# A change to a kernel

A Trainium2 kernel in Tile. Each change is traced through the code before it is run; then its result is given, and at the end why.

## The reference

~~~python
import numpy as np
import jax
import jax.numpy as jnp
def _softmax(x, axis=-1):
    return jax.nn.softmax(x, axis=axis)
def _gelu(x):
    return jax.nn.gelu(x, approximate=True)
def _silu(x):
    return jax.nn.silu(x)
def _sigmoid(x):
    return jax.nn.sigmoid(x)
def _layernorm(x, axis=-1, eps=1e-05):
    m = jnp.mean(x, axis=axis, keepdims=True)
    v = jnp.var(x, axis=axis, keepdims=True)
    return (x - m) / jnp.sqrt(v + eps)
def _scatter_add(tgt, idx, src, axis=0):
    return tgt.at[idx].add(src)
def _segment_sum(src, seg, n):
    return jax.ops.segment_sum(src, seg, n)
kernel_name = 'mk_adaln_d1_jaxref_r4_b07c2d'
def setup_inputs(seed: int=0):
    np.random.seed(seed)
    _w = jnp.asarray
    def _L0_attn_setup():
        import jax, jax.numpy as jnp
        import numpy as np
        B, P, D = (8, 256, 256)
        H, N = (16, 64)
        key = jax.random.key(seed)
        k1, k2, k3 = jax.random.split(key, 3)
        inputs = jax.random.normal(k1, (B, P, D), dtype=jnp.float32)
        w_qkv = jax.random.normal(k2, (H, 3, D, N), dtype=jnp.float32) * 0.05
        w_o = jax.random.normal(k3, (N * H, D), dtype=jnp.float32) * 0.05
        return {'inputs': inputs, 'w_qkv': w_qkv, 'w_o': w_o}
    _L0_attn_in = _L0_attn_setup()
    def _L0_ffn_setup():
        import jax, jax.numpy as jnp
        import numpy as np
        B, S, HID, DFF, E, K = (4, 512, 256, 1024, 8, 512)
        key = jax.random.key(seed)
        ks = jax.random.split(key, 4)
        sc_h = 1.0 / np.sqrt(HID)
        sc_f = 1.0 / np.sqrt(DFF)
        return {'x': jax.random.normal(ks[0], (B, S, HID), jnp.float32), 'router_w': jax.random.normal(ks[1], (HID, E), jnp.float32) * sc_h, 'router_b': jnp.zeros((E,), jnp.float32), 'w1': jax.random.normal(ks[2], (E, HID, DFF), jnp.float32) * sc_h, 'b1': jnp.zeros((E, DFF), jnp.float32), 'w2': jax.random.normal(ks[3], (E, DFF, HID), jnp.float32) * sc_f, 'b2': jnp.zeros((E, HID), jnp.float32)}
    _L0_ffn_in = _L0_ffn_setup()
    _L0_c = _w((lambda *s: np.random.randn(*s).astype(np.float32) * 0.05)(8, 256))
    _L0_wmod = _w((lambda *s: np.random.randn(*s).astype(np.float32) * 0.05)(256, 6 * 256) * 256 ** (-0.5))
    _d = {'L0_attn_inputs': _L0_attn_in['inputs'], 'L0_attn_w_qkv': _L0_attn_in['w_qkv'], 'L0_attn_w_o': _L0_attn_in['w_o'], 'L0_ffn_router_w': _L0_ffn_in['router_w'], 'L0_ffn_router_b': _L0_ffn_in['router_b'], 'L0_ffn_w1': _L0_ffn_in['w1'], 'L0_ffn_b1': _L0_ffn_in['b1'], 'L0_ffn_w2': _L0_ffn_in['w2'], 'L0_ffn_b2': _L0_ffn_in['b2'], 'L0_c': _L0_c, 'L0_wmod': _L0_wmod}
    _x0 = _d['L0_attn_inputs']
    _d['L0_attn_inputs'] = jax.random.normal(jax.random.fold_in(jax.random.key(seed), 1), (8, 1024, 256), dtype=_x0.dtype)
    del _x0
    return _d
def reference(L0_attn_inputs, L0_attn_w_qkv, L0_attn_w_o, L0_ffn_router_w, L0_ffn_router_b, L0_ffn_w1, L0_ffn_b1, L0_ffn_w2, L0_ffn_b2, L0_c, L0_wmod):
    def _L0_attn_ref(inputs, w_qkv, w_o):
        import jax, jax.numpy as jnp
        import numpy as np
        B, P, D = (8, 256, 256)
        H, N = (16, 64)
        proj = jnp.einsum('bpv,havn->bhapn', inputs, w_qkv)
        q = proj[:, :, 0]
        k = proj[:, :, 1]
        v = proj[:, :, 2]
        head_dim = q.shape[-1]
        scale = 1.0 / jnp.sqrt(jnp.asarray(head_dim, dtype=jnp.float32))
        scores = jnp.einsum('bhqn,bhkn->bhqk', q, k) * scale
        attn = jax.nn.softmax(scores, axis=-1)
        out = jnp.einsum('bhqk,bhkn->bhqn', attn, v)
        b, h, p, n = out.shape
        concat = out.transpose(0, 2, 1, 3).reshape(b, p, h * n)
        return jnp.einsum('bpi,ij->bpj', concat, w_o)
    def _L0_ffn_ref(x, router_w, router_b, w1, b1, w2, b2):
        import jax, jax.numpy as jnp
        import numpy as np
        B, S, HID, DFF, E, K = (4, 512, 256, 1024, 8, 512)
        b, s, h = x.shape
        xf = x.reshape(-1, h)
        logits = xf @ router_w + router_b
        scores = jax.nn.softmax(logits, axis=-1)
        G, idx = jax.lax.top_k(scores.T, K)
        toks = xf[idx]
        h1 = jax.nn.relu(jnp.einsum('ekh,ehf->ekf', toks, w1) + b1[:, None, :])
        eo = jnp.einsum('ekf,efh->ekh', h1, w2) + b2[:, None, :]
        contrib = (eo * G[..., None]).reshape(-1, h)
        y = jnp.zeros_like(xf).at[idx.reshape(-1)].add(contrib)
        return y.reshape(b, s, h)
    x = L0_attn_inputs
    mod = (_silu(L0_c) @ L0_wmod).reshape(L0_c.shape[0], 6, 1, -1)
    sa, ca, ga, sb, cb, gb = (mod[:, 0], mod[:, 1], mod[:, 2], mod[:, 3], mod[:, 4], mod[:, 5])
    ga = (2 * (ga >= 0) - 1) * jnp.maximum(jnp.abs(ga), 0.25)
    gb = (2 * (gb >= 0) - 1) * jnp.maximum(jnp.abs(gb), 0.25)
    h = _layernorm(x, axis=-1) * (1 + ca) + sa
    x = x + ga * _L0_attn_ref(h, L0_attn_w_qkv, L0_attn_w_o)
    h = _layernorm(x, axis=-1) * (1 + cb) + sb
    x = x + gb * _L0_ffn_ref(h, L0_ffn_router_w, L0_ffn_router_b, L0_ffn_w1, L0_ffn_b1, L0_ffn_w2, L0_ffn_b2)
    return x
_drawn_inputs = setup_inputs
def setup_inputs(seed=0):
    import zlib
    import numpy as np
    out = dict(_drawn_inputs(seed))
    spreads = {'L0_ffn_router_b': (0.0, 2.0), 'L0_ffn_b1': (0.0, 2.0), 'L0_ffn_b2': (0.0, 2.0)}
    factors = {'L0_attn_w_qkv': 3.036, 'L0_attn_w_o': 3.014}
    for name, (base, spread) in spreads.items():
        noise = np.random.default_rng([zlib.crc32(name.encode()), seed]).standard_normal(out[name].shape)
        drawn = base * np.exp(spread * noise) if base else spread * noise
        out[name] = jnp.asarray(drawn.astype(out[name].dtype))
    for name, factor in factors.items():
        out[name] = (out[name] * factor).astype(out[name].dtype)
    return out
~~~

## The kernel

This version passes the check below. Parts that the changes do not touch are left out, as marked.

~~~python
from contextlib import ExitStack
import concourse.bass as bass
import concourse.tile as tile
from concourse import mybir
from concourse._compat import with_exitstack
from concourse.masks import make_identity, make_upper_triangular
F32 = mybir.dt.float32
BF16 = mybir.dt.bfloat16
F16 = mybir.dt.float16
I32 = mybir.dt.int32
U16 = mybir.dt.uint16
AF = mybir.ActivationFunctionType
ALU = mybir.AluOpType
AX = mybir.AxisListType
PSUM = bass.MemoryType.PSUM
DRAM = bass.MemoryType.DRAM
P = 128
# ... lines 18 to 34 left out
):
    nc = tc.nc
    B, S, D = x.shape
    H, _, _, N = w_qkv.shape
    E, _, F = w1.shape
# ... lines 40 to 44 left out
    QB = 512
    FC = F // P
    KT = K // P
# ... lines 48 to 50 left out
    const = ctx.enter_context(tc.tile_pool(name="const", bufs=1))
# ... lines 52 to 54 left out
    ones = const.tile([P, P], F32, name="ones")
    nc.gpsimd.memset(ones, 1.0)
# ... lines 57 to 59 left out
    rb = const.tile([P, E], F32, name="rb")
    three = const.tile([P, P], BF16, name="three")
    nc.vector.memset(three, 0.0)
    for j in range(2):
        nc.vector.memset(three[j * N : j * N + 3, :], 1.0)
# ... lines 65 to 83 left out
    def keep_on(dst, n):
        for _ in range(n):
            nc.tensor.matmul(
                dst, three, three.unsqueeze(1).to_broadcast([P, 4, P]), start=True, stop=True
            )
    def rstd_of(pool, mv, n, name, eng=nc.gpsimd):
# ... lines 90 to 92 left out
        nc.gpsimd.tensor_tensor(rs, ve, mhalf[:, :1].to_broadcast([P, n]), ALU.pow)
# ... lines 94 to 101 left out
    NSU = B * NP * 2
    PB = 16
    QH = QB // 2
# ... lines 105 to 107 left out
    work = attn.enter_context(tc.tile_pool(name="work", bufs=2))
    small = attn.enter_context(tc.tile_pool(name="small", bufs=4))
    ps_s = attn.enter_context(tc.tile_pool(name="ps_s", bufs=2, space=PSUM))
    ps_b = attn.enter_context(tc.tile_pool(name="ps_b", bufs=1, space=PSUM))
    ps_av = attn.enter_context(tc.tile_pool(name="ps_av", bufs=1, space=PSUM))
    ps_m = attn.enter_context(tc.tile_pool(name="ps_m", bufs=1, space=PSUM))
# ... lines 114 to 138 left out
    for i in range(NT // 2):
        t = work.tile([P, 2, D], F32, tag="p", name=f"x_first{i}", bufs=PB)
        x_first.append(t)
# ... lines 142 to 152 left out
    def late_loads():
# ... lines 154 to 159 left out
        nc.sync.dma_start(rb, router_b.rearrange("(o e) -> o e", o=1).to_broadcast([P, E]))
# ... lines 161 to 163 left out
    def mod_silu():
        pt = ps_m.tile([P, KC, B], F32, tag="mm", name="pt")
# ... lines 166 to 171 left out
    def mod_columns():
# ... lines 173 to 180 left out
        nc.scalar.activation(modT[:, KC:, :], pm[:, KC:, :], AF.Identity, bias=ones[:, :1])
    def mod_rows(i):
        if i == 0:
            mod_row.append(work.tile([B, 4 * D], F32, tag="rb", name="mrow", bufs=1))
        mrow = mod_row[0]
        pr = bank([B, 2 * D], f"pr{i}")
        for k in range(KC):
            nc.tensor.matmul(
                pr, sT[:, k, :], wm[1 + i][:, k, :], start=(k == 0), stop=(k == KC - 1)
            )
        mod_row.append(pr)
    def mod_copy(i):
        nc.scalar.copy(mod_row[0][:, 2 * i * D : (2 * i + 2) * D], mod_row.pop())
# ... lines 194 to 197 left out
    def gate_side(i, j):
# ... lines 199 to 202 left out
        sizes.append(side)
    def gate_size(i, j):
        g = mod_row[0][:, i * D : (i + 1) * D]
        op, bound = ((ALU.max, 0.25), (ALU.min, -0.25))[j]
        size = small.tile([B, D], F32, tag="at", name=f"size{i}_{j}", bufs=2)
        nc.gpsimd.tensor_scalar(size, g, bound, 1.0, op0=op, op1=ALU.mult)
        nc.gpsimd.tensor_mul(size, size, sizes.pop())
        sizes.append(size)
    def gate_add(i):
        g = mod_row[0][:, i * D : (i + 1) * D]
        nc.gpsimd.tensor_add(g, sizes.pop(0), sizes.pop(0))
    def search_consts(k):
        pool = nc.gpsimd
        if k == 0:
            t = small.tile([P, E, NCT], F32, tag="at", name="whole", bufs=2)
# ... lines 218 to 232 left out
        pool.tensor_copy(
            mine_of[:, : ND * E].rearrange("p (k e) -> p k e", e=E),
            own.unsqueeze(1).to_broadcast([P, ND, E]),
# ... lines 236 to 241 left out
    tops, turned, rows_of, less, probs, sums, avs = {}, {}, {}, {}, {}, {}, {}
    oT_d = [dram.tile([NP, P, S], F32, name=f"oT_d{b}") for b in range(B)]
    steps = {}
    def at(g, where, f, *args):
        steps.setdefault((g, where), []).append((f, args))
    def run(g, where):
        for f, args in steps.pop((g, where), ()):
            f(*args)
    ln_x = {}
    early = [(ps_s, "s")] * 2 + [(ps_m, "mm"), (ps_av, "av")] + [
        (ps_b, "less"), (ps_m, "mm"), (ps_av, "av")
    ] * 3 + [(ps_m, "mm"), (ps_av, "av"), (ps_av, "av")]
    def bank(shape, name):
        pool, tag = early.pop(0) if early else (ps_m, "mm")
        return pool.tile(shape, F32, tag=tag, name=name)
# ... lines 257 to 275 left out
    def ln_out(b, t):
        if t == 0:
            hTs[b] = work.tile([P, KC, S], F32, tag="hT", name=f"hT{b}")
        xt = ln_x.pop((b, t))[0]
# ... lines 280 to 305 left out
    def half_turns(srcs, name):
        pt = ps_s.tile([P, 2, QB], F32, tag="s", name=name)
# ... lines 308 to 356 left out
    def scores_mm(u, c):
        b, p, h = unit(u)
        qt, kt = qks[b, p, 0], qks[b, p, 1]
        ps = ps_s.tile([P, 2, QB], F32, tag="s", name=f"s{u}_{c}")
        n = P if c < NT // 2 else N
        for k in range(0, P, n):
            for j in range(2):
                r = slice(j * N, (j + 1) * N)
                nc.tensor.matmul(
                    ps[k : k + n, j, :], kt[r, c * P + k : c * P + k + n],
                    qt[r, h * QB : (h + 1) * QB], start=True, stop=True,
                )
        return ps
    def scores_out(u, c, ps):
        probs[u, c] = work.tile([P, 2, QB], F32, tag="p", name=f"p{u}_{c}", bufs=PB)
        nc.scalar.copy(probs[u, c], ps)
    def scores_max(u, c, ps):
        if c == 0:
            return
        if c == 1:
            tops[u] = work.tile([P, 2, QB], F32, tag="top", name=f"top{u}", bufs=1)
        nc.vector.tensor_tensor(tops[u], probs[u, 0] if c == 1 else tops[u], ps, ALU.max)
    def max_turn(u):
        top = tops.pop(u)
        turned[u] = ps_b.tile([P, 2, 8, N], F32, tag="less", name=f"tt{u}")
# ... lines 382 to 388 left out
    def split_max(u):
        tt = turned.pop(u)
# ... lines 391 to 397 left out
        whole, rest = (nm[:, i, :].rearrange("p (j t) -> p j t", j=2) for i in range(2))
        nc.vector.tensor_copy(part[0], whole)
        nc.vector.tensor_sub(rest, whole, part[0])
        nc.vector.tensor_copy(part[1], rest)
        nc.vector.tensor_sub(part[2], rest, part[1])
    def max_rows(u):
        pn = ps_m.tile([P, QB], BF16, tag="mm", name=f"pn{u}")
# ... lines 405 to 410 left out
        rows_of[u] = work.tile([P, QB], BF16, tag="nr", name=f"nr{u}")
        nc.scalar.copy(rows_of[u], pn)
    def max_spread(u):
        less[u] = ps_b.tile([P, 2, QB], F32, tag="less", name=f"less{u}")
        rows = rows_of.pop(u)
        for j in range(2):
            r = slice(j * N, (j + 1) * N)
            nc.tensor.matmul(less[u][:, j, :], three[r, :], rows[r, :], start=True, stop=True)
    def subtract(u, c):
        nc.vector.tensor_tensor(probs[u, c], probs[u, c], less[u], ALU.add)
    def exp_of(u, c):
        nc.scalar.activation(probs[u, c], probs[u, c], AF.Exp)
    def values_mm(u, c):
        b, p, h = unit(u)
        if c == 0:
            avs[u] = ps_av.tile([P, QB], F32, tag="av", name=f"av{u}")
# ... lines 427 to 433 left out
    def values_out(u):
# ... lines 435 to 440 left out
        nc.scalar.copy(oTs[b, p][:, h * QB : (h + 1) * QB], avs.pop(u))
    def add_up(u, i):
        pts = [probs.pop((u, 2 * i + k)) for k in range(2)]
        if i == 0:
            sums[u] = work.tile([P, 2, QB], F32, tag="acc", name=f"acc{u}")
# ... lines 446 to 451 left out
    def den_out(u):
        pd = ps_m.tile([P, QH], F32, tag="mm", name=f"pd{u}")
        den_mm(pd, sums.pop(u))
        den_store(u, pd)
    def den_mm(pd, src, start=True, stop=True):
        for j in range(2):
            for i in range(2):
                r = (2 * j + i) * 32
                nc.tensor.matmul(
                    pd[r : r + 32, :], ones[:, :32], src[:, j, i * QH : (i + 1) * QH],
                    start=start, stop=stop, tile_position=(0, r),
                )
    def den_store(u, pd):
# ... lines 465 to 467 left out
        if (b, p) == (B - 1, NP - 2):
            dst = den_d[b, p, h] = dram.tile([2, QB], F32, name=f"den_d{b}_{p}_{h}")
        else:
            if h == 0:
                den_d[b, p] = dram.tile([2, S], F32, name=f"den_d{b}_{p}")
            dst = den_d[b, p][:, h * QB : (h + 1) * QB]
        nc.sync.dma_start(dst.rearrange("j (i q) -> j i q", i=2), den[::32, :])
    dens = {}
    def den_load(b, p):
        dens[b, p] = small.tile([P, 2 * S // P], F32, tag="dq", name=f"dq{b}_{p}", bufs=2)
        nc.sync.dma_start(
            dens[b, p], den_d.pop((b, p)).rearrange("j s -> (j s)").rearrange("(p c) -> p c", p=P)
        )
    def den_inv(b, p):
        nc.vector.reciprocal(dens[b, p], dens[b, p])
        rd = dram.tile([2, S], F32, name=f"rden_d{b}_{p}")
        nc.sync.dma_start(
            rd.rearrange("j s -> (j s)").rearrange("(p c) -> p c", p=P), dens.pop((b, p))
        )
        rden_d[b, p] = rd
    def den_spread(b, p):
        dens[b, p] = work.tile([P, S], F32, tag="rb", name=f"rb{b}_{p}", bufs=1)
        rd = rden_d.pop((b, p))
        for j in range(2):
            nc.sync.dma_start(
                dens[b, p][j * N : (j + 1) * N, :], rd[j : j + 1, :].to_broadcast([N, S])
            )
    def den_mul(b, p):
        oT = oTs.pop((b, p))
        nc.gpsimd.tensor_tensor(oT, oT, dens.pop((b, p)), ALU.mult)
# ... lines 498 to 502 left out
    raw = {}
    def half_load(h):
        d = tail["dq", h] = small.tile([P, 2 * QB // P], F32, tag="dq", name=f"dq_half{h}", bufs=2)
# ... lines 506 to 508 left out
    def half_inv(h):
        nc.vector.reciprocal(tail["dq", h], tail["dq", h])
        rd = tail["rd", h] = dram.tile([2, QB], F32, name=f"rden_half{h}")
# ... lines 512 to 514 left out
    def half_spread(h):
        t = tail["rb", h] = work.tile([P, QB], F32, tag="rb", name=f"rb_half{h}", bufs=1)
        for j in range(2):
            nc.sync.dma_start(
                t[j * N : (j + 1) * N, :], tail["rd", h][j : j + 1, :].to_broadcast([N, QB])
            )
    def half_mul(h):
        at_hand[B - 1, NP - 2] = oTs[B - 1, NP - 2]
        half = oTs[B - 1, NP - 2][:, h * QB : (h + 1) * QB]
        nc.gpsimd.tensor_tensor(half, half, tail["rb", h], ALU.mult)
    def tail_set():
# ... lines 526 to 529 left out
        nc.sync.dma_start(tail["gate"], mod_d[B - 1 : B, :D].to_broadcast([P, D]))
# ... lines 531 to 537 left out
    def tail_gates():
        w = wo[:, 4:, :]
        nc.vector.tensor_tensor(
            w, w, tail["gate"].unsqueeze(1).to_broadcast([P, NP - 4, D]), ALU.mult
# ... lines 542 to 559 left out
    def part_out(t):
        if "part" not in tail:
            tail["part"] = work.tile([P, 4, D], F32, tag="ot", name="part")
        po = ps_m.tile([P, D], F32, tag="mm", name=f"part{t}")
# ... lines 564 to 570 left out
    def fill(t, p0, p1):
        if not pos:
            for i in range(2):
                po = ps_s.tile([P, 2, QB], F32, tag="s", name=f"po_last{i}")
# ... lines 575 to 577 left out
    def late_den(u, cs=(), acc=True, start=True):
        if start:
            tail["pd"] = ps_m.tile([P, QH], F32, tag="mm", name=f"pd{u}")
        for c in cs:
            den_mm(tail["pd"], probs.pop((u, c)), start=(start and c == cs[0]), stop=False)
        if acc:
            den_mm(tail["pd"], sums.pop(u), start=False)
# ... lines 585 to 587 left out
    def late_spread(u):
        rb = tail["rb"] = ps_m.tile([P, QB], F32, tag="mm", name=f"rb{u}")
        for i in range(2):
            nc.tensor.matmul(
                rb[:, i * QH : (i + 1) * QH], tail["pick"][:, i, :], tail["den"],
                start=True, stop=True,
            )
    def late_mul(u):
        b, p, h = unit(u)
        at_hand[b, p] = oTs[b, p]
        half = oTs[b, p][:, h * QB : (h + 1) * QB]
        nc.vector.tensor_mul(half, half, tail["rb"])
# ... lines 600 to 622 left out
    def add_norm(t):
        row, rs, mv = o_h[B - 1, t]
        if t in by_pool:
            h2, (plus, times) = row[:, :D], (mods[B - 1][:, m, :] for m in range(2))
# ... lines 627 to 630 left out
            nc.gpsimd.tensor_add(h2, h2, plus)
# ... lines 632 to 638 left out
    def out_load(b, t):
        if t == 0:
            mods[b] = work.tile([P, 3, D], F32, tag="mod", name=f"mod{b}", bufs=1)
            nc.sync.dma_start(
                mods[b].rearrange("p m d -> p (m d)"),
                mod_d[b : b + 1, :].to_broadcast([P, 3 * D]),
# ... lines 645 to 651 left out
    def out_proj(pool, b, t):
        n = f"{b}_{t}"
        po = pool.tile([P, D], F32, tag="mm", name=f"po{n}")
        ot = o_t.pop((b, t))
# ... lines 656 to 662 left out
    def out_add(b, t):
        n = f"{b}_{t}"
        po = o_t.pop((b, t))
        x1 = o_x[b, t]
        tmp = small.tile([P, D], F32, tag="at", name=f"at{n}", bufs=2)
# ... lines 668 to 675 left out
    def out_norm(b, t):
# ... lines 677 to 679 left out
        x1 = o_x.pop((b, t))[:, 0, :]
# ... lines 681 to 687 left out
    def out_turn(pool, b, t, tag="mm"):
# ... lines 689 to 704 left out
    def out_route(pool, b, t, tag="mm"):
        pl = pool.tile([P, 2, E], F32, tag=tag, name=f"pl{b}_{t}")
        route_rows(pl, o_x.pop((b, t)), range(2))
# ... lines 708 to 716 left out
    def logits(b, t, pl):
        n = f"{b}_{t}"
        lg = small.tile([P, 2, E], F32, tag="lg", name=f"lg{n}", bufs=2)
        nc.vector.tensor_add(lg, pl, rb.unsqueeze(1).to_broadcast([P, 2, E]))
# ... lines 721 to 737 left out
        if b == B - 1:
            to_table(b, t, nc.vector)
    def to_table(b, t, eng):
        ex, den = o_x.pop((b, t))
        ct, ci = divmod(b * NT + t, KT)
        eng.tensor_tensor(
            scores[:, ci : ci + 2, :, ct], ex, den.unsqueeze(2).to_broadcast([P, 2, E]), ALU.mult
        )
    def out_store(b, t):
        if b < B - 1:
            to_table(b, t, nc.gpsimd)
        tt = b * NT + t
        for i in range(2):
            row = o_h.pop((b, t + i))
            ct, ci = divmod(tt + i, KT)
            nc.gpsimd.tensor_copy(row[:, D:], scores[:, ci, :, ct])
            nc.sync.dma_start(rows_d[(tt + i) * P : (tt + i + 1) * P, :ROW], row)
            nc.sync.dma_start(h2_d[(tt + i) * P : (tt + i + 1) * P, :], row[:, :D])
    def gates(b):
        nc.sync.dma_start(
            rows_d[b * S : (b + 1) * S, ROW:], gb_d[b : b + 1, :].to_broadcast([S, D])
        )
    def last_mods():
        b = B - 1
        mods[b] = small.tile([P, 2, D], F32, tag="lnx", name=f"mod{b}", bufs=2)
        nc.sync.dma_start(
            mods[b].rearrange("p m d -> p (m d)"), mod_d[b : b + 1, D:].to_broadcast([P, 2 * D])
        )
    def raw_load():
        t = small.tile([P, 2, D], F32, tag="lnx", name="raw", bufs=2)
        t = t.rearrange("p m d -> p (m d)")
        w = 2 * E
# ... lines 770 to 776 stand in the diff
            nc.sync.dma_start(
                raw["mod"][:, m], mod_d[B - 1, (m + 1) * D : (m + 2) * D].rearrange("(k p) -> p k", p=P)
            )
    def raw_weights():
        for m in range(2):
            nc.gpsimd.tensor_tensor(
                raw["rw"][:, :, m], rw, raw["mod"][:, m].unsqueeze(2).to_broadcast([P, KC, E]),
                ALU.mult,
            )
        all_k = raw["rw"].rearrange("p k m e -> p k (m e)")
        nc.gpsimd.tensor_add(raw["sum"], all_k[:, 0], all_k[:, 1])
# ... lines 788 to 799 stand in the diff
    for i in (2, 0):
        at(-1, "m1", qk_task, 0, 0, i)
    at(-1, "m1", ln_out, 0, 2)
    for t in range(3, NT // 2):
        at(0, "m1", ln_out, 0, t)
    at(0, "m1", v_task, 0, 0, 0)
    for i in (1, 3):
        at(i // 2, "m1", qk_task, 0, 0, i)
    for t in (1, 2):
        at(t + 1, "m1", v_task, 0, 0, t)
    for b in range(B):
        for p in range(NP):
            P0 = 8 * (b * NP + p)
            for i, g in enumerate((-7, -6, -5, -2)):
                if P0:
                    at(P0 + g, "m1", qk_task, b, p, i)
            if p % 2 == 0:
                for t, g in enumerate((-9, -3, -1, 5)):
                    if P0 or g > 0:
                        at(P0 + g, "m1", v_task, b, p // 2, t)
            if b == B - 1 and p >= NP - 2:
                continue
            d = 2
            at(P0 + 17 + d, "load", den_load, b, p)
            at(P0 + 18 + d, "post", den_inv, b, p)
            at(P0 + 19 + d, "load", den_spread, b, p)
            at(P0 + 20 + d, "pool", den_mul, b, p)
        if b + 1 < B:
            for t in range(NT):
                g = 64 * (b + 1) + 18 + 8 * t
                late = 0
                if b + 1 == B - 1:
# ... lines 832 to 835 left out
                at(g, "m2", out_proj, ps_m, b, t)
                at(g + 1, "add", out_add, b, t)
                at(g + 1, "sum", out_sum, b, t)
                at(g + 2, "post", out_stats, b, t)
                at(g + 3, "pool", out_norm, b, t)
                if t % 2:
                    g += 6 - late
                    at(g, "turn", out_turn, None, b, t - 1)
                    at(g + 1, "head", out_route, ps_m, b, t - 1)
                    at(g + 2, "post", out_exp, b, t - 1)
                    at(g + 4, "post", out_score, b, t - 1)
                    at(g + 5, "pool", out_store, b, t - 1)
    for u in range(NSU - 2):
        at(4 * u + (13 if u < NSU - 3 else 11), "m2", den_out, u)
    for b in range(B):
        at(64 * b + 30, "load", gates, b)
    for i in range(2):
        at(4 + i, "m1", mod_rows, i)
        at(4 + i, "m2", mod_copy, i)
    gate_steps = [(mod_plus,)]
    for i in (0, 3):
        for j in range(2):
            gate_steps += [(gate_side, i, j), (gate_size, i, j)]
        gate_steps.append((gate_add, i))
    for k, f in enumerate(gate_steps):
        at(7 + k, "pool", *f)
    at(7 + len(gate_steps), "load", mod_store)
    for k in range(2):
        at(20 + 2 * k, "pool", search_consts, k)
    G = 4 * NSU
    at(G - 56, "load", tail_set)
    for p in range(4):
        at(G - 51 + 4 * p, "pool", tail_gate, p)
    at(G - 9, "load", tail_load)
# ... lines 870 to 877 stand in the diff
        at(G + g, "load", half_load, h)
        at(G + g + 1, "post", half_inv, h)
        at(G + g + 2, "load", half_spread, h)
        at(G + g + 3, "pool", half_mul, h)
    at(G, "post", tail_gates)
    at(G, "m1", fill, 0, 0, 4)
    at(G + 1, "m1", fill, 0, 4, 6)
    at(G + 1, "m2", late_den, NSU - 2, range(4, NT))
    at(G + 2, "post", late_inv, NSU - 2)
    at(G + 2, "m1", fill, 0, 6, 7)
    at(G + 2, "m1", fill, 1, 0, 4)
    at(G + 3, "m1", late_spread, NSU - 2)
    at(G + 3, "post", late_mul, NSU - 2)
    at(G + 3, "m1", fill, 1, 4, 7)
    for t in range(2):
        at(G + 4, "m1", fill, t, 7, 8)
        at(G + 4, "pool", add_x, t)
    at(G + 4, "pool", part_add)
    at(G + 5, "m1", late_den, NSU - 1, range(4, 6), False)
    at(G + 5, "pool", add_norm, 0)
    engines = mybir.EngineType
    ctx.enter_context(
        tc.manual_schedule(engines={engines.PE, engines.Activation, engines.DVE})
    )
    with tc.manual_schedule():
        first_loads()
        late_loads()
        spin = ps_b.tile([P, 2, QB], F32, tag="less", name="spin")
        spin = spin[:, 0, :].rearrange("p (i m) -> p i m", i=4)
        keep_on(spin, 2)
        mod_silu()
        keep_on(spin, 5)
# ... lines 910 to 916 left out
        keep_on(spin, 2)
# ... lines 918 to 923 left out
        while g < 4 * NSU + LAG or steps:
# ... lines 925 to 936 left out
            if turns:
                max_turn(u - 1)
                split_max(u - 1)
                if exps and not behind:
                    exp_of(*exps.pop(0))
# ... lines 942 to 950 left out
            for _ in range((0, 2, 2, 2)[gm]):
                if subs:
                    subtract(*subs.pop(0))
            run(g, "add")
            run(g, "sum")
            for ucp in fresh:
                scores_max(*ucp)
                if subs:
                    subtract(*subs.pop(0))
            for uc in subs:
                subtract(*uc)
            run(g, "m1")
# ... lines 963 to 995 left out
        def turn_two():
            pt = ps_b.tile([P, 2, 2 * D], F32, tag="less", name="pth_two")
# ... lines 998 to 1001 left out
        def turn_last(i, t, pool, tag):
# ... lines 1003 to 1005 left out
        def route_in(rows):
            if 0 in rows:
                last["pl", 2] = ps_b.tile([P, 4, E], F32, tag="less", name="pl_four")
            for i in rows:
                for k in range(KC):
                    for m in range(2):
                        nc.tensor.matmul(
                            last["pl", 2][m * N : (m + 1) * N, i, :],
                            turned_rows[:, i, k, m * N : (m + 1) * N],
                            raw["rw"][:, k, 1] if i == 3 else rw[:, k, :],
                            start=(k == 0), stop=(k == KC - 1),
                        )
        def keep_warm(n):
            if "spin" not in last:
                last["spin"] = ps_m.tile([P, 4, P], F32, tag="mm", name="spin_last")
            keep_on(last["spin"], n)
        def route(t, pool, tag):
            last["pl", t] = pool.tile([P, 2, E], F32, tag=tag, name=f"pl{b}_{t}")
            route_rows(last["pl", t], o_x.pop((b, t)), range(2))
        softs = {}
        def logits_of(k, t, n):
            w = spare[:, k * 80 : (k + 1) * 80]
            lg = w[:, : n * E].rearrange("p (i e) -> p i e", e=E)
            nm, den = (w[:, m : m + n] for m in (64, 72))
            softs[k] = lg, nm, den
            wide = [P, n, E]
            if n == 2:
                nc.vector.tensor_add(lg, last["pl", t], rb.unsqueeze(1).to_broadcast(wide))
            else:
                nc.vector.tensor_add(
                    lg[:, :3], last["pl", t][:, :3], rb.unsqueeze(1).to_broadcast([P, 3, E])
                )
                nc.vector.scalar_tensor_tensor(
                    lg[:, 3], last["pl", t][:, 3], raw["rs"], raw["plus"], op0=ALU.mult, op1=ALU.add
                )
            nc.vector.tensor_reduce(nm, lg, AX.X, ALU.max)
            nc.vector.tensor_tensor(lg, lg, nm.unsqueeze(2).to_broadcast(wide), ALU.subtract)
        def raw_scale():
            row, rs, mv = o_h[b, NT - 1]
            raw["rs"] = rs
            nc.vector.scalar_tensor_tensor(
# ... lines 1047 to 1053 stand in the diff
            row, rs, mv = o_h[b, NT - 1]
            h2, (plus, times) = row[:, :D], (mods[b][:, m, :] for m in range(2))
            nc.scalar.activation(
                h2, tail["x"][:, NT - 1, :], AF.Identity, scale=rs, bias=raw["less"]
            )
            nc.gpsimd.tensor_mul(h2, h2, times)
            nc.gpsimd.tensor_add(h2, h2, plus)
            o_h[b, NT - 1] = row
        def exp_all(k):
            nc.scalar.activation(softs[k][0], softs[k][0], AF.Exp)
        def scores_of(k, ts):
            lg, nm, den = softs[k]
            nc.vector.tensor_reduce(den, lg, AX.X, ALU.add)
            nc.vector.reciprocal(den, den)
            if len(ts) == 2:
                ct, ci = divmod(b * NT + ts[0], KT)
                nc.vector.tensor_tensor(
                    scores[:, ci : ci + 2, :, ct], lg,
                    den.unsqueeze(2).to_broadcast([P, 2, E]), ALU.mult,
                )
                return
            first = b * NT // KT
            pair = scores[:, 2:4, :, first : first + 2].rearrange("p i e c -> p i c e")
            nc.vector.tensor_tensor(
                pair, lg.rearrange("p (i c) e -> p i c e", i=2),
                den.rearrange("p (i c) -> p i c", i=2).unsqueeze(3).to_broadcast([P, 2, 2, E]),
                ALU.mult,
            )
        u = NSU - 1
        for f, *args in (
            (add_norm, 1), (late_inv, u), (fill, 2, 0, NP), (turn, 0, ps_av, "av"),
            (late_spread, u), (route, 0, ps_b, "less"), (add_x, 2), (late_mul, u),
            (add_norm, 2), (fill, 4, 4, NP), (logits_of, 0, 0, 2), (exp_all, 0),
# ... lines 1087 to 1093 stand in the diff
            (exp_all, 2),
            (scores_of, 2, (2, 6, 3, 7)), (out_store, b, 0), (out_store, b, 2),
            (out_store, b, 4), (out_store, b, 6),
        ):
            f(*args)
    assert not steps, sorted(steps)
    attn.close()
    ew1 = ctx.enter_context(tc.tile_pool(name="ew1", bufs=4))
    fr = ctx.enter_context(tc.tile_pool(name="first_rows", bufs=1))
    ew2 = ctx.enter_context(tc.tile_pool(name="ew2", bufs=4))
    first_rows = [fr.tile([P, D], F32, name=f"first_row{j}") for j in range(KT)]
    ex_w = {}
    def room(e):
        ex_w[e] = (
            ew1.tile([P, KC, F], F32, tag="w1", name=f"w1_{e}"),
            ew2.tile([P, FC, D], F32, tag="w2", name=f"w2_{e}"),
        )
    def load_w1(e):
        nc.sync.dma_start(ex_w[e][0], w1[e].rearrange("(k p) f -> p k f", p=P))
    def load_w2(e, eng=nc.sync):
        eng.dma_start(ex_w[e][1], w2[e].rearrange("(f p) d -> p f d", p=P))
    def load_expert(e):
        room(e)
        load_w1(e)
        load_w2(e)
    for e in range(4):
        room(e)
    for e in range(4):
        load_w2(e, nc.scalar if e in (1, 2) else nc.sync)
    for e in range(4):
        load_w1(e)
    rt = ctx.enter_context(tc.tile_pool(name="route", bufs=1))
# ... lines 1126 to 1142 left out
    nc.sync.dma_start(
        b2_sb.rearrange("p e d -> p (e d)"),
        b2.rearrange("(o e) d -> o (e d)", o=1).to_broadcast([P, E * D]),
    )
    none = rt.tile([P, 1], I32, name="none")
    with tc.tile_pool(name="search", bufs=2) as se, tc.tile_pool(
        name="pos", bufs=1
    ) as po_, tc.tile_pool(name="se_ps", bufs=2, space=PSUM) as sps, tc.tile_pool(
        name="pos_ps", bufs=1, space=PSUM
    ) as pps:
# ... lines 1153 to 1162 left out
        for dst, shape, pattern, mult in (
            (iota_lo, [P, LO], [[1, LO]], 0), (iota_hi, [P, HI], [[1, HI]], 0),
            (part, [P, 1], [[0, 1]], 1), (first, [P, KT, C], [[P, KT], [P * KT, C]], 0),
        ):
            i = counters[dst.name] = po_.tile(shape, I32, name=f"i_{dst.name}")
            nc.gpsimd.iota(i, pattern=pattern, base=0, channel_multiplier=mult)
        nc.gpsimd.memset(none, 0)
        p_sc = [pps.tile([P, KT // 2, P], F32, name=f"p_sc{h}") for h in range(2)]
        for i in range(KT):
            nc.tensor.transpose(
                p_sc[i // 2][:, i % 2, :], scores[:, i].rearrange("p e c -> p (e c)"), ident
            )
        with tc.manual_schedule():
            bits = [t.rearrange("p i t -> p (i t)").bitcast(I32) for t in p_sc]
# ... lines 1177 to 1195 left out
            def firsts():
                nc.scalar.copy(
                    first.rearrange("p (k c) r -> p k c r", k=KT),
                    counters[first.name].unsqueeze(3).to_broadcast([P, KT, C, R]),
# ... lines 1200 to 1206 left out
            def search(key, nb, least, beside):
# ... lines 1208 to 1213 left out
                for s in range(nb // 3):
# ... lines 1215 to 1242 left out
                    for f, *args in beside[s : s + 1]:
                        f(*args)
                    base = se.tile([P, NS + 1], F32, tag="base", name=f"base{n}")
                    nc.vector.tensor_scalar(
                        base, upto if bit else upto_h, float(1 << bit) / (NS + 1), cand[:, :1],
                        op0=ALU.mult, op1=ALU.add,
                    )
                    cnt = se.tile([P, ND, E], BF16, tag="cnt", name=f"cnt{n}")
                    nc.vector.tensor_copy(cnt, pt)
                    nc.tensor.matmul(
                        pc[:, : ND * E], ones_b, cnt.rearrange("p k e -> p (k e)"),
                        start=True, stop=True,
                    )
                    ge = se.tile([P, ND * E + NA], F32, tag="ge", name=f"ge{n}")
                    num = se.tile([P, 1], F32, tag="num", name=f"num{n}")
                    nc.vector.scalar_tensor_tensor(
                        ge, pc, float(K), mine_of, op0=ALU.is_ge, op1=ALU.mult, accum_out=num
                    )
                    cand = se.tile([P, NS + 1], F32, tag="cand", name=f"cand{n}")
                    nc.vector.scalar_tensor_tensor(
                        cand, num.to_broadcast([P, NS + 1]), float(1 << bit), base,
                        op0=ALU.mult, op1=ALU.add,
                    )
                return cand[:, :1]
            t_top = search(top, 30 - LB, 0, (
                (low_bits, 0), (low_bits, 1), (low_short,), (folded,), (ready,),
            ))
            key = po_.tile([P, K], U16, name="key")
            more = po_.tile([P, K], U16, name="more")
            nc.vector.tensor_scalar(
                more, top, t_top, float((1 << 16) - 1), op0=ALU.is_gt, op1=ALU.mult
            )
# ... lines 1275 to 1280 stand in the diff
            count = po_.tile([P, 2], F32, name="count")
            nc.vector.tensor_scalar(gt, key, thr, None, op0=ALU.is_gt)
            nc.scalar.activation(spare, gt, AF.Copy, accum_out=count[:, :1])
            nc.vector.tensor_scalar(eq, key, thr, None, op0=ALU.is_equal)
            nc.scalar.activation(spare, eq, AF.Copy, accum_out=count[:, 1:])
            p_of = [pps.tile([P, KT, P], BF16, name=f"p_of{j}") for j in range(2)]
            for j, mask in enumerate((gt, eq)):
                for i in range(KT):
                    nc.tensor.transpose(p_of[j][:, i, :], mask[:, i * P : (i + 1) * P], ident_b)
                nc.vector.tensor_copy(of[:, j, :, :C], p_of[j][:, :, :C])
            for j in range(2):
                nc.vector.tensor_scalar(
                    many[:, j, :], ones_b, count[:, j : j + 1], None, op0=ALU.mult
                )
            for j in range(2):
                nc.scalar.copy(of[:, j, :, C:], p_of[j][:, :, C:])
    ew = ctx.enter_context(tc.tile_pool(name="ework", bufs=2))
    ps_ids = ctx.enter_context(tc.tile_pool(name="ps_ids", bufs=1, space=PSUM))
    ps_x = ctx.enter_context(tc.tile_pool(name="ps_x", bufs=2, space=PSUM))
    ps_h = ctx.enter_context(tc.tile_pool(name="ps_h", bufs=3, space=PSUM))
    ps_o = ctx.enter_context(tc.tile_pool(name="ps_o", bufs=2, space=PSUM))
    out_rows = out.rearrange("b s d -> (b s) d")
    chosen = {}
    scatters = []
    ordered = {engines.PE, engines.Activation, engines.DVE}
    ranks = []
    early_row = []
    def fetch(row, table, at):
        nc.gpsimd.indirect_dma_start(
            out=row, out_offset=None, in_=table,
            in_offset=bass.IndirectOffsetOnAxis(ap=at, axis=0),
        )
    def count_up(cols):
        if not ranks:
            ranks.extend(ps_x.tile([P, KT, P], F32, tag="px", name=f"rank{j}") for j in range(2))
        for j, before in enumerate((((0, earlier_h),), ((0, whole_h), (1, earlier_h)))):
            out_j, of_j = ranks[j][:, :, cols], of[:, j, :, cols]
            nc.tensor.matmul(out_j, upto_b, of_j, start=True, stop=False)
            for i in range(KT - 1):
                rest = [P, KT - 1 - i, cols.stop - cols.start]
                nc.tensor.matmul(
                    out_j[:, i + 1 :], ones_b, of_j[:, i : i + 1].to_broadcast(rest),
                    start=False, stop=False,
                )
            for m, mask in before:
                nc.tensor.matmul(
                    out_j, many[:, m, :],
# ... lines 1328 to 1334 stand in the diff
                src = t.rearrange("p i (e c) -> p i e c", c=C)[:, :, e - (1 if e else 0)]
                put(
                    half[:, e].rearrange("p (i c) r -> p i c r", i=KT),
                    src.unsqueeze(3).to_broadcast([P, KT, C, R]),
                )
    def places(es):
        cols = slice(es.start * C, es.stop * C)
        n = cols.stop - cols.start
        at = []
        for j in range(2):
            t = ew.tile([P, KT, n], F32, tag=f"at{j}", name=f"at{j}_{es.start}", bufs=1)
            nc.vector.tensor_tensor(t, ranks[j][:, :, cols], of[:, j, :, cols], ALU.mult)
            at.append(t)
        slot = ew.tile([P, KT, n], I32, tag="slot", name=f"slot{es.start}", bufs=1)
# ... lines 1349 to 1354 stand in the diff
        ):
# ... lines 1356 to 1361 stand in the diff
            [P, KT * C, n // R, R]
        )
    def entries(e, numbers=True):
        at_hi = ew.tile([P, KT * C, HI], BF16, tag="at_hi", name=f"at_hi{e}")
        ids = ew.tile([P, KT * C, 2 * HI], BF16, tag="ids", name=f"ids{e}")
        hot = ew.tile([P, KT * C, LO], BF16, tag="hot", name=f"hot{e}")
        many_hi, many_lo = [P, KT * C, HI // R, R], [P, KT * C, LO // R, R]
        in_runs = lambda t: t.rearrange("p m (g r) -> p m g r", r=R)
        nc.vector.tensor_tensor(
            in_runs(at_hi), hi[:, e].unsqueeze(2).to_broadcast(many_hi), spread(iota_hi, HI),
            ALU.is_equal,
        )
        nc.vector.tensor_tensor(
            in_runs(ids[:, :, :HI]), in_runs(at_hi),
            first.unsqueeze(2).to_broadcast(many_hi), ALU.mult,
        )
        chosen[e] = hot, ids, at_hi
        if numbers:
            tokens(e)
        n = KT * C // 2 if e == 0 else KT * C
        for i in range(0, KT * C, n):
            s = slice(i, i + n)
            nc.vector.tensor_tensor(
                in_runs(hot[:, s]), spread(iota_lo, LO)[:, s],
                lo[:, e, s].unsqueeze(2).to_broadcast([P, n, LO // R, R]), ALU.is_equal,
            )
    def tokens(e):
        hot, ids, at_hi = chosen[e]
        nc.scalar.mul(ids[:, :, HI:], at_hi, part)
        chosen[e] = hot, ids
    def choose(e):
        hot, ids = chosen[e]
# ... lines 1394 to 1405 left out
    def gather(e):
# ... lines 1407 to 1420 left out
        for j in range(KT):
# ... lines 1422 to 1426 left out
            rows.append(row)
# ... lines 1428 to 1442 left out
    def inner(e, f, t0=0, n=K):
        tok, rows, xT, h1 = chosen[e]
        ph = ps_h.tile([P, n], F32, tag="ph", name=f"ph{e}_{f}_{t0}")
        for k in range(KC):
            nc.tensor.matmul(
                ph, ex_w[e][0][:, k, f * P : (f + 1) * P], xT[:, k, t0 : t0 + n],
                start=(k == 0), stop=(k == KC - 1),
            )
        nc.scalar.activation(
            h1[:, f, t0 : t0 + n], ph, AF.Relu, bias=b1_sb[:, e, f : f + 1]
        )
    def outer(e, j):
# ... lines 1455 to 1471 left out
                    mybir.DependencyInfo(
                        mybir.DependencyClass.Sync, mybir.DependencyReason.DATA
                    ),
                    reason="behind this tile's bias and the expert before",
                )
            return
        nc.vector.tensor_add(eo, po, b2_sb[:, e, :])
        weigh(eo, eo, e, j)
        scatters.append(send(eo, e, j))
    def weigh(eo, src, e, j):
        rows = chosen[e][1]
        nc.vector.scalar_tensor_tensor(
            eo, src, rows[j][:, D + e : D + e + 1], rows[j][:, ROW:], op0=ALU.mult, op1=ALU.mult
        )
    def send(eo, e, j):
        tok = chosen[e][0]
        return nc.gpsimd.indirect_dma_start(
            out=out_rows,
            out_offset=bass.IndirectOffsetOnAxis(ap=tok[:, j : j + 1], axis=0),
            in_=eo, in_offset=None, compute_op=ALU.add,
        )
    def bias_alone(e, j):
        eo = ew.tile([P, D], F32, tag="eo", name=f"eb{e}_{j}", bufs=4)
        weigh(eo, b2_sb[:, e, :], e, j)
        scatters.append(send(eo, e, j))
    with tc.manual_schedule():
        fetch(first_rows[0], h2_d, none)
        row = ew.tile([P, WIDE], F32, tag="row0", name="erow0_0")
        nc.gpsimd.memset(row[:, :1], 0.0)
        early_row.append(row)
        count_up(slice(0, C))
        places(slice(0, 1))
# ... lines 1504 to 1515 stand in the diff
        with tc.manual_schedule(engines=set(ordered) if e == E - 1 else None):
            cuts = {0: (0, P, 2 * P, K), E - 1: (0, K // 2, K)}.get(e, (0, K))
            spans = [(t0, t1 - t0) for t0, t1 in zip(cuts, cuts[1:])]
            if e == 0:
                turn(0, *spans[0])
                digits_of((2, 3, 4))
            if 0 < e < E - 1:
                if e == 1:
                    digits_of((5, 6, 7))
                entries(e + 1)
            for k, (t0, n) in enumerate(spans):
                whole = FC if (e, k) != (E - 1, 1) else FC - 3
                for f in range(whole):
                    inner(e, f, t0, n)
                    if e == 0 and t0 + n < K and f == FC // 2:
                        turn(0, *spans[k + 1])
                        if k == 0:
                            entries(1, False)
                    if e == 0 and t0 + n == K and f == 0:
                        tokens(1)
                    if t0 + n == K and e + 1 < E:
                        if f == FC // 2:
                            choose(e + 1)
                        if f == FC // 2 + 1:
                            gather(e + 1)
                if e == E - 1 or t0 + n == K:
                    for j in range(t0 // P if e == E - 1 else 0, (t0 + n) // P):
                        for f in range(whole, FC):
                            inner(e, f, j * P, P)
                        outer(e, j)
                        if e + 1 < E and j == 2:
                            turn(e + 1)
# ... lines 1548 to 1556 left out
def kernel(**inputs):
# ... lines 1558 to 1564 left out
    for name in _INS:
        a = _np.ascontiguousarray(inputs[name])
        arrays[f"in_{name}_dram"] = a
        args.append(nc.dram_tensor(f"in_{name}_dram", a.shape, _mybir.dt.from_np(a.dtype), kind="ExternalInput").ap())
    for i, (shape, dtype) in enumerate(_OUTS):
        dt = _mybir.dt.from_np(_np.dtype(dtype))
        args.append(nc.dram_tensor(f"out_{i}_dram", shape, dt, kind="ExternalOutput").ap())
# ... lines 1572 to 1576 left out
~~~

## The check

Each version is built for the chip and then run in the instruction-level simulator with its race detector on. The run must end, and the outputs must be finite and agree with the reference within bounds. A version can fail by a data race, a semaphore race, a deadlock, NaN or inf, wrong values, a read of memory that it has not written, or a refusal by the build. The simulator fills memory that was never written with NaN and refuses most reads of bytes that still belong to an earlier tile. Tile gives a tile its slot at its first write; tiles of one tag take their slots in the order in which the code first writes them, while other ready work may be reordered; a deadlock over slots is found when the kernel is built.

## Change 1, to the kernel above

~~~diff
--- before.py
+++ after.py
@@ -770,7 +770,7 @@
         raw["mod"] = t[:, : 2 * KC].rearrange("p (m k) -> p m k", m=2)
         raw["rw"] = t[:, 32 : 32 + KC * w].rearrange("p (k m e) -> p k m e", k=KC, m=2)
         raw["sum"] = t[:, 96 : 96 + w]
-        raw["rb"] = t[:, 128 : 128 + w]
+        raw["rb"] = t[:, 128 : 128 + E]
         raw["plus"] = t[:, 160 : 160 + E]
         raw["less"] = t[:, 192 : 193]
         for m in range(2):
@@ -788,12 +788,10 @@
         for k in range(2, KC):
             nc.gpsimd.tensor_add(raw["sum"], raw["sum"], all_k[:, k])
     def raw_sum():
-        raw["pr"] = ps_m.tile([P, 2 * E], F32, tag="mm", name="pr_raw")
+        raw["pr"] = ps_s.tile([P, 2 * E], F32, tag="s", name="pr_raw")
         nc.tensor.matmul(raw["pr"], ones, raw["sum"], start=True, stop=True)
     def raw_rest():
-        pr = raw.pop("pr")
-        nc.vector.tensor_add(raw["rb"][:, :E], pr[:, :E], rb)
-        nc.vector.tensor_copy(raw["rb"][:, E:], pr[:, E:])
+        nc.vector.tensor_add(raw["rb"], raw["pr"][:, :E], rb)
     for t, g in enumerate((36, 40, 44, 52)):
         for b in range(1, B):
             ln_task(b, t, 64 * (b - 1) + g)
@@ -870,8 +868,6 @@
     at(G - 2, "load", last_mods)
     at(G - 56, "load", raw_load)
     at(G - 50, "pool", raw_weights)
-    at(G - 36, "m1", raw_sum)
-    at(G - 36, "pool", raw_rest)
     for t, g in zip((4, 5, 6, 7), (-5, -3, -2, -1)):
         at(G + g, "m1", part_out, t)
     for h, g in ((0, -2), (1, 0)):
@@ -1047,7 +1043,7 @@
                 raw["less"], mv[:, 0, 0:1], -1.0, rs, op0=ALU.mult, op1=ALU.mult
             )
             nc.vector.scalar_tensor_tensor(
-                raw["plus"], raw["rb"][:, E:], raw["less"], raw["rb"][:, :E],
+                raw["plus"], raw["pr"][:, E:], raw["less"], raw["rb"],
                 op0=ALU.mult, op1=ALU.add,
             )
         def raw_row():
@@ -1087,7 +1083,7 @@
             (scores_of, 0, (0, 1)), (add_x, 4), (fill, 5, 4, NP), (add_norm, 4), (add_x, 5),
             (fill, 6, 4, NP), (add_x, 6), (add_norm, 5), (fill, 3, 0, NP), (add_norm, 6),
             (add_x, 3), (fill, 7, 4, NP), (turn, 4, ps_av, "av"), (turn_two,), (add_x, 7),
-            (add_norm, 3), (turn_last, 3, 7, ps_s, "s"),
+            (add_norm, 3), (turn_last, 3, 7, ps_s, "s"), (raw_sum,), (raw_rest,),
             (route, 4, ps_m, "mm"), (turn_last, 2, 3, ps_av, "av"), (route_in, (0, 1)),
             (logits_of, 1, 4, 2), (raw_scale,), (route_in, (3,)), (route_in, (2,)),
             (exp_all, 1), (raw_row,), (scores_of, 1, (4, 5)), (logits_of, 2, 2, 4),
@@ -1275,6 +1271,11 @@
             nc.vector.scalar_tensor_tensor(key, top, t_top, low, op0=ALU.is_equal, op1=ALU.mult)
             nc.vector.tensor_tensor(key, key, more, ALU.max)
             thr = search(key, LB, 1, ())
+            for _ in range(4):
+                nc.tensor.matmul(
+                    p_sc[0], three, three.unsqueeze(1).to_broadcast([P, KT // 2, P]),
+                    start=True, stop=True,
+                )
             gt = po_.tile([P, K], BF16, name="gt")
             eq = po_.tile([P, K], BF16, name="eq")
             spare = po_.tile([P, K], BF16, name="spare")
@@ -1328,7 +1329,7 @@
                     mask[:, cols].unsqueeze(1).to_broadcast([P, KT, cols.stop - cols.start]),
                     start=False, stop=(m == j),
                 )
-    digit_of = []
+    digit_of, paced = [], []
     def digits_of(es, low=None):
         for half, t, put in zip((hi, lo), digit_of[-1], (nc.vector.tensor_copy, low or nc.scalar.copy)):
             for e in es:
@@ -1349,6 +1350,7 @@
         nc.vector.scalar_tensor_tensor(
             slot, at[0], -1.0, at[1], op0=ALU.add, op1=ALU.add
         )
+        paced.extend((at[0], at[1], at[1], at[1]))
         whole = []
         for i, (op, by) in enumerate(
             ((ALU.arith_shift_right, LO.bit_length() - 1), (ALU.bitwise_and, LO - 1))
@@ -1356,6 +1358,7 @@
             t = ew.tile([P, KT, n], I32, tag=f"int{i}", name=f"int{i}_{es.start}", bufs=1)
             nc.vector.tensor_single_scalar(t, slot, by, op=op)
             whole.append(t)
+        paced.append(whole[1])
         digit_of.append(whole)
     def spread(t, n):
         return t.rearrange("p (g r) -> p g r", r=R).unsqueeze(1).to_broadcast(
@@ -1504,12 +1507,24 @@
         digits_of((0,))
         entries(0)
         count_up(slice(C, E * C))
+        spin = ps_h.tile([P, QB], F32, tag="ph", name="spin_e")
+        wide = spin.rearrange("p (i m) -> p i m", i=4)
+        keep_on(wide, 2)
         choose(0)
+        keep_on(wide, 1)
         gather(0)
-        spin = ps_h.tile([P, QB], F32, tag="ph", name="spin_e")
-        keep_on(spin.rearrange("p (i m) -> p i m", i=4), 14)
+        keep_on(wide, 4)
+        paced.clear()
         places(slice(1, E))
         digits_of((1,))
+        for t in paced:
+            t = t[:, : KT // 2].rearrange("p i n -> p (i n)")
+            if t.dtype == F32:
+                n = t.shape[-1]
+                nc.tensor.matmul(spin[:, :n], ones, t, start=True, stop=True)
+            else:
+                t = t.bitcast(BF16)
+                nc.tensor.matmul(spin[:, : t.shape[-1]], three, t, start=True, stop=True)
         row = hi[:, 1].rearrange("p m r -> p (m r)")
         nc.tensor.matmul(spin[:, : KT * C * R], three, row, start=True, stop=True)
     for e in range(E):
~~~

### Trace

1. Hunks in order, no judgement.
 - `raw["rb"]` shrinks to `t[:, 128 : 128 + E]`, 8 columns.
 - `raw_sum` takes `pr_raw` from `ps_s` tag `"s"` instead of `ps_m` tag `"mm"`. `raw_rest` becomes one vector add and leaves `raw["pr"]` in place.
 - The two `at(G - 36, ...)` entries go.
 - `raw_scale` reads `raw["pr"][:, E:]` and `raw["rb"]`.
 - `(raw_sum,), (raw_rest,)` enter the tail list after `(turn_last, 3, 7, ps_s, "s")`.
 - Four matmuls into `p_sc[0]` follow `thr = search(key, LB, 1, ())`.
 - `paced` is a new list. `places` adds `at[0]`, `at[1]` three times, and `whole[1]`.
 - `spin` (`ps_h`, tag `"ph"`) is made before `choose(0)`. `keep_on` runs 2, 1 and 4 times, and then one matmul runs per `paced` entry.

2. Names and first reads of the raw path. `raw["sum"]` is written by `raw_weights` at G-50 and read by `raw_sum` in the tail. `raw["pr"]` is written by that matmul, which is the first read's only source. `raw_rest` reads columns 0..7, and `raw_scale` reads columns 8..15. `raw_scale` stands two lines later in the list. All 16 columns are written by one `start=True, stop=True` matmul. No other printed line reads `raw["pr"]` or `raw["rb"]`, so nothing reads them during the old G-36 to tail interval.

3. Is the value the same? Before: `raw["rb"][:, E:] = pr[:, E:]`, then `plus = that * less + rb part`. Now `pr[:, E:]` is the in0 directly. The arithmetic is equal, since the old copy was F32 to F32.

4. Is the new operand legal? `scalar_tensor_tensor` has in0 in PSUM, scalar `raw["less"]` in SBUF and in1 `raw["rb"]` in SBUF. The Trainium skill's PSUM page allows one tensor input from PSUM to a VectorE instruction and reads a second as zeros; here there is exactly one. `raw_rest` also has one: `pr` in PSUM, `rb` in the const pool. All start at partition 0.

5. Can the fourth `"s"` tile of the tail find a slot? `ps_s` has `bufs=2`, each slot [P,2,512] F32, or 2 banks. The sum is ps_s 4, ps_b 2, ps_av 1, ps_m 1, giving 8, unchanged. The tail's holders are `po_last0` and `po_last1`, made in `fill`; together 2 x 1024 floats, which is eight 256-wide results, t = 0..7. Next comes `turn_last(3, 7)`, then `pr_raw`.
 The list before it holds fills 2,4,5,6,3,7 and `add_x` 2,4,5,6,3,7; fills and `add_x` 0 and 1 are placed at G to G+4. The body of `add_x` is left out, but the passing `turn_last` already waits for one of the two. Whichever of them `pr_raw` needs, every `fill` and every `add_x` stands earlier. The PE wait therefore points backwards only, and no cycle forms.

6. Does a later `"s"` tile push out `pr_raw` before `raw_scale`? After it the list names `ps_m`, `ps_av` and `ps_b` (`route`, `turn_last(2,3)`, `route_in` using "pl_four"). No `"s"` request follows, so the two slots hold the turn and `pr_raw` to the end. PE's writes during the vector reads go to other banks.

7. What waited on the removed G-36 block? It was an `"mm"` tile with one vector reader pair. Removing it takes one request from a one-slot rotation; the neighbours' order stays. The `bank` list `early` is not touched. The SBUF tile "raw" was already read in the tail through `raw["rw"]` and `raw["less"]`, so its slot is not held any longer.

8. `p_sc[0]`: shape [P, KT//2, P]. K=512 gives KT=4, so [128,2,128] F32, 1 KiB in one bank. The moving operand `three` broadcast to [P,2,P] streams 256 columns, within 512. `three` sits in `const`, all of it written by the memset to 0. Is live data destroyed? `bits` aliases `p_sc`. The lines after `thr` read `key`, `thr`, `gt`, `eq`, `count` and `p_of`. `key` is `po_.tile([P, K], U16)` in SBUF, already computed from `top` and `low`. Lines 1177-1195 that form `top` are left out; even if it aliases PSUM, no read of it follows. Earlier readers of the bank stand before the write, and Tile orders that write-after-read. The tile has its own slot in `pps`, so no other tile reuses it before the pool closes.

9. `paced` by hand. The first call `places(slice(0, 1))` adds five entries with n = C. `paced.clear()` empties them, so the `bufs=1` slots at0, at1, int1 are not pinned by a later read. The second call has E*C = 128 by the transpose of `p e c`, so C = 16 and n = 7*16 = 112. Entries: at0, at1, at1, at1 (F32) and int1 (I32), each [P,4,112].
 For F32, `t[:, :2]` flattened is [P,224]; `spin[:, :224]` with `ones` F32 matches. For I32, 224 words bitcast to BF16 are 448 columns; `spin` has 512. Both fit one 2 KiB bank.

10. Could those reads see wrong or odd bytes? `slot` is a separate tile, so `at[0]` and `at[1]` are not overwritten after the multiply. `whole[1]` is `slot & (LO-1)`: small nonnegative integers, whose halves as BF16 are tiny denormals and zeros, never NaN or inf. `ranks * of` is finite. The results land in `spin`, which nobody reads. `places` has no third call, so none of these slots is asked for again.

11. Does the PE order close a cycle? PE: `count_up(slice(C, E*C))`, 2 spins, `choose(0)`, 1, gather, 4, then `paced` matmuls. The first of these waits for the vector multiply, which reads `ranks` from the earlier `count_up` and needs the old at slot, freed by the first `slot` computation. The `int1` tile needs int1_0 free, last read by `digits_of((0,))`, also earlier. All waits go back in program order.

12. `spin` earlier in `"ph"` (3 slots): the tag's printed users are `spin` and the `ph` tiles of `inner`, all later; the left-out `choose` and `gather` bodies are not guessed at. `spin`'s first write is its own matmul, and its last is the existing `row` matmul. Banks: 1+2+3+2 = 8, unchanged.

13. New function-level assignments `wide`, `paced`, `n`, `t`: the printed helpers take `t` and `n` as parameters or assign them. `t.dtype` and `t.shape` are read on access patterns. The bitcast from a 4-byte to a 2-byte dtype is the only builder form not seen elsewhere in print.

14. Weighing: no fault was found. The riskiest access is the vector read of `raw["pr"]` in a recycled `"s"` slot. It is closed by `(add_x, 7)` standing before `(raw_sum,)` and by no later `"s"` tile. Second is the overwrite of `p_sc[0]`, closed by `gt` reading `key` in SBUF. The forecast is a pass.

Verdict before the run: it passes the check (chance of passing: 87 in 100).

### Result

The version passed the check. It also gave the right result on a Trainium2 chip.

## Why change 1 passed

A near version produced NaN or inf:

~~~text
NonfiniteError: slot1_27501 has 53840 nan elements, 93.88950892857143%
~~~

From that version to this one:

~~~diff
--- before.py
+++ after.py
@@ -1351,5 +1351,5 @@
             slot, at[0], -1.0, at[1], op0=ALU.add, op1=ALU.add
         )
-        paced.extend((*at, slot))
+        paced.extend((at[0], at[1], at[1], at[1]))
         whole = []
         for i, (op, by) in enumerate(
@@ -1359,5 +1359,5 @@
             nc.vector.tensor_single_scalar(t, slot, by, op=op)
             whole.append(t)
-        paced.extend(whole)
+        paced.append(whole[1])
         digit_of.append(whole)
     def spread(t, n):
~~~

The tightest spot is the padding read `t = t.bitcast(BF16)` ahead of `nc.tensor.matmul(spin[:, : t.shape[-1]], three, t, start=True, stop=True)`. It interprets integer words as BF16 pairs. The code computes `slot` as `at[0] - 1 + at[1]`, so an entry with both products zero holds -1, whose two halves are both BF16 NaN. The arithmetic shift in `whole[0]` keeps -1.

The near version appended `slot` and all of `whole`. Its message names `slot1_27501`, matching `name=f"slot{es.start}"` for `places(slice(1, E))`. 53840 NaNs at 93.8895% means 57344 elements: 128 partitions times 448 BF16 columns, exactly the `[:, : KT // 2]` view of 2 x 112 words. The share sits near the 93.75% left when 512 of 8192 tokens are chosen.

The passing version appends `whole[1]` alone among the integer tiles. `ALU.bitwise_and` with `LO - 1` turns -1 into `LO - 1`, small and nonnegative, so neither half is NaN. The remaining entries are the finite F32 tiles `at[0]` and `at[1]`, read without a bitcast. The -1 follows from the code; rejection of NaN on the way comes from the message. No printed line reads `spin`, so the near fault is a rejected intermediate; its effect on a chip was not run.

The trace in hindsight. The forecast was right. Step 10 decided it: `whole[1]` is masked, its BF16 halves are "never NaN or inf", and the F32 products are finite. It did not note that `slot` holds -1, the reason the choice of tiles matters. Step 14 put the risk on `raw["pr"]` and `p_sc[0]` instead.

Steps 5, 8 and 12 touch left-out lines (`add_x` and `fill` bodies, the forming of `top`, `choose` and `gather`). The pass settles that the 4-byte to 2-byte bitcast builds, and that the recycled `"s"` slot and the `p_sc[0]` overwrite cause no failure in this check. The chip run gave the right result too.

To carry over. When a change feeds integer tiles to a matmul through a BF16 bitcast just to keep the engine busy, work out the stored bit patterns: an I32 -1 is two BF16 NaNs, and the check rejects it even where no printed line reads the result.
